# Layer-0 cross-attention scores: issuing even and odd head groups as interleaved pairs, with a new PSUM bank plan

A Trainium2 kernel in raw Bass, reviewed for correctness before it was run.

## The reference

~~~python
import numpy as np
import jax
import jax.numpy as jnp
def _softmax(x, axis=-1):
    return jax.nn.softmax(x, axis=axis)
def _gelu(x):
    return jax.nn.gelu(x, approximate=True)
def _silu(x):
    return jax.nn.silu(x)
def _sigmoid(x):
    return jax.nn.sigmoid(x)
def _layernorm(x, axis=-1, eps=1e-05):
    m = jnp.mean(x, axis=axis, keepdims=True)
    v = jnp.var(x, axis=axis, keepdims=True)
    return (x - m) / jnp.sqrt(v + eps)
def _scatter_add(tgt, idx, src, axis=0):
    return tgt.at[idx].add(src)
def _segment_sum(src, seg, n):
    return jax.ops.segment_sum(src, seg, n)
kernel_name = 'mk_flamingo_gated_d2_seqx_r8_74a391'
def setup_inputs(seed: int=0):
    np.random.seed(seed)
    _w = jnp.asarray
    def _rec_inputs():
        import jax
        import jax.numpy as jnp
        _rk = jax.random.key(seed)
        x = -0.0002928 + 1 * jax.random.normal(jax.random.fold_in(_rk, 1), (8, 128, 128), jnp.float32)
        _lenS = 128 - jax.random.randint(jax.random.fold_in(_rk, 7), (8,), 0, max(1, 128 // 4) + 1, jnp.int32)
        _lenS2 = 120 - jax.random.randint(jax.random.fold_in(_rk, 8), (8,), 0, max(1, 120 // 4) + 1, jnp.int32)
        _ctx_1024P = jax.random.normal(jax.random.fold_in(_rk, 11), (8, 16, 128), jnp.float32)
        _ctx_1024c = jax.random.dirichlet(jax.random.fold_in(_rk, 511), 0.3 * jnp.ones((16,), jnp.float32), (8, 120))
        _ctx_1024t = jnp.einsum('bsk,bkd->bsd', _ctx_1024c, _ctx_1024P)
        _ctx_1024t = _ctx_1024t * jax.lax.rsqrt(jnp.mean(jnp.square(_ctx_1024t)) + 1e-12) * 0.953939
        ctx_1024 = 4.13588e-05 + 0.999923 * (_ctx_1024t + 0.3 * jax.random.normal(jax.random.fold_in(_rk, 611), (8, 120, 128), jnp.float32))
        _g = jax.random.normal(jax.random.fold_in(_rk, 9001), (2, 2), jnp.float32)
        _g = jnp.sign(_g) * jnp.maximum(jnp.abs(_g), 1.0) + (_g == 0) * 1.0
        g_xattn = _g[0]
        g_ffn = _g[1]
        return (x, ctx_1024, g_xattn, g_ffn)
    x, ctx_1024, g_xattn, g_ffn = _rec_inputs()
    def _L0_xattn_setup():
        import jax, jax.numpy as jnp
        import numpy as np
        DIM = 128
        NUM_HEADS = 16
        DIM_HEAD = 64
        INNER = NUM_HEADS * DIM_HEAD
        SCALE = DIM_HEAD ** (-0.5)
        def _layernorm(x, gamma, beta, eps=1e-05):
            mu = jnp.mean(x, axis=-1, keepdims=True)
            var = jnp.mean(jnp.square(x - mu), axis=-1, keepdims=True)
            return (x - mu) * jax.lax.rsqrt(var + eps) * gamma + beta
        key = jax.random.key(seed)
        ks = jax.random.split(key, 8)
        B, SQ, SK = (2, 256, 512)
        x = jax.random.normal(ks[0], (B, SQ, DIM), dtype=jnp.float32)
        context = jax.random.normal(ks[1], (B, SK, DIM), dtype=jnp.float32)
        ln_gamma = jnp.ones((DIM,), jnp.float32)
        ln_beta = jnp.zeros((DIM,), jnp.float32)
        w_q = jax.random.normal(ks[2], (DIM, INNER), dtype=jnp.float32) / np.sqrt(DIM)
        w_kv = jax.random.normal(ks[3], (DIM, 2 * INNER), dtype=jnp.float32) / np.sqrt(DIM)
        w_out = jax.random.normal(ks[4], (INNER, DIM), dtype=jnp.float32) / np.sqrt(INNER)
        b_out = jnp.zeros((DIM,), jnp.float32)
        gate = jnp.array([0.5], jnp.float32)
        return {'x': x, 'context': context, 'ln_gamma': ln_gamma, 'ln_beta': ln_beta, 'w_q': w_q, 'w_kv': w_kv, 'w_out': w_out, 'b_out': b_out, 'gate': gate}
    _L0_xattn_all = _L0_xattn_setup()
    _L0_xattn_in = {k: v for k, v in _L0_xattn_all.items() if k in ('ln_gamma', 'ln_beta', 'w_q', 'w_kv', 'w_out', 'b_out', 'gate')}
    del _L0_xattn_all
    def _L0_ffn_setup():
        import jax, jax.numpy as jnp
        import numpy as np
        B, T, C = (4, 256, 128)
        E, H, K = (8, 256, 2)
        key = jax.random.key(seed)
        ks = jax.random.split(key, 7)
        s_in = 1.0 / np.sqrt(C)
        s_hid = 1.0 / np.sqrt(H)
        return {'x': jax.random.normal(ks[0], (B, T, C), dtype=jnp.float32), 'gate_w': jax.random.uniform(ks[1], (C, E), jnp.float32, -s_in, s_in), 'gate_b': jnp.zeros((E,), jnp.float32), 'w1': jax.random.uniform(ks[2], (E, C, H), jnp.float32, -s_in, s_in), 'b1': jax.random.uniform(ks[3], (E, H), jnp.float32, -s_in, s_in), 'w2': jax.random.uniform(ks[4], (E, H, C), jnp.float32, -s_hid, s_hid), 'b2': jax.random.uniform(ks[5], (E, C), jnp.float32, -s_hid, s_hid)}
    _L0_ffn_all = _L0_ffn_setup()
    _L0_ffn_in = {k: v for k, v in _L0_ffn_all.items() if k in ('gate_w', 'gate_b', 'w1', 'b1', 'w2', 'b2')}
    del _L0_ffn_all
    def _L1_xattn_setup():
        import jax, jax.numpy as jnp
        import numpy as np
        DIM = 128
        key = jax.random.key(seed)
        ks = jax.random.split(key, 8)
        B, Sx, Sy, D = (4, 256, 256, DIM)
        s = 1.0 / np.sqrt(D)
        return {'x': jax.random.normal(ks[0], (B, Sx, D), jnp.float32), 'y': jax.random.normal(ks[1], (B, Sy, D), jnp.float32), 'Wq': jax.random.normal(ks[2], (D, D), jnp.float32) * s, 'bq': jnp.zeros((D,), jnp.float32), 'Wk': jax.random.normal(ks[3], (D, D), jnp.float32) * s, 'bk': jnp.zeros((D,), jnp.float32), 'Wv': jax.random.normal(ks[4], (D, D), jnp.float32) * s, 'bv': jnp.zeros((D,), jnp.float32)}
    _L1_xattn_all = _L1_xattn_setup()
    _L1_xattn_in = {k: v for k, v in _L1_xattn_all.items() if k in ('Wq', 'bq', 'Wk', 'bk', 'Wv', 'bv')}
    del _L1_xattn_all
    def _L1_ffn_setup():
        import jax, jax.numpy as jnp
        import numpy as np
        B, T, C = (2, 64, 128)
        I = 512
        E = 8
        K = 2
        key = jax.random.key(seed)
        ks = jax.random.split(key, 8)
        s = 0.02
        return {'x': jax.random.normal(ks[0], (B, T, C), jnp.float32), 'Wr1': jax.random.normal(ks[1], (C, C // 4), jnp.float32) * s, 'br1': jnp.zeros((C // 4,), jnp.float32), 'Wr2': jax.random.normal(ks[2], (C // 4, E), jnp.float32) * s, 'br2': jnp.zeros((E,), jnp.float32), 'Ws1': jax.random.normal(ks[3], (C, I), jnp.float32) * s, 'bs1': jnp.zeros((I,), jnp.float32), 'Ws2': jax.random.normal(ks[4], (I, C), jnp.float32) * s, 'bs2': jnp.zeros((C,), jnp.float32), 'We1': jax.random.normal(ks[5], (E, C, I), jnp.float32) * s, 'be1': jnp.zeros((E, I), jnp.float32), 'We2': jax.random.normal(ks[6], (E, I, C), jnp.float32) * s, 'be2': jnp.zeros((E, C), jnp.float32)}
    _L1_ffn_all = _L1_ffn_setup()
    _L1_ffn_in = {k: v for k, v in _L1_ffn_all.items() if k in ('Wr1', 'br1', 'Wr2', 'br2', 'Ws1', 'bs1', 'Ws2', 'bs2', 'We1', 'be1', 'We2', 'be2')}
    del _L1_ffn_all
    return {'x': x, 'ctx_1024': ctx_1024, 'g_xattn': g_xattn, 'g_ffn': g_ffn, 'L0_xattn_ln_gamma': _L0_xattn_in['ln_gamma'], 'L0_xattn_ln_beta': _L0_xattn_in['ln_beta'], 'L0_xattn_w_q': _L0_xattn_in['w_q'], 'L0_xattn_w_kv': _L0_xattn_in['w_kv'], 'L0_xattn_w_out': _L0_xattn_in['w_out'], 'L0_xattn_b_out': _L0_xattn_in['b_out'], 'L0_xattn_gate': _L0_xattn_in['gate'], 'L0_ffn_gate_w': _L0_ffn_in['gate_w'], 'L0_ffn_gate_b': _L0_ffn_in['gate_b'], 'L0_ffn_w1': _L0_ffn_in['w1'], 'L0_ffn_b1': _L0_ffn_in['b1'], 'L0_ffn_w2': _L0_ffn_in['w2'], 'L0_ffn_b2': _L0_ffn_in['b2'], 'L1_xattn_Wq': _L1_xattn_in['Wq'], 'L1_xattn_bq': _L1_xattn_in['bq'], 'L1_xattn_Wk': _L1_xattn_in['Wk'], 'L1_xattn_bk': _L1_xattn_in['bk'], 'L1_xattn_Wv': _L1_xattn_in['Wv'], 'L1_xattn_bv': _L1_xattn_in['bv'], 'L1_ffn_Wr1': _L1_ffn_in['Wr1'], 'L1_ffn_br1': _L1_ffn_in['br1'], 'L1_ffn_Wr2': _L1_ffn_in['Wr2'], 'L1_ffn_br2': _L1_ffn_in['br2'], 'L1_ffn_Ws1': _L1_ffn_in['Ws1'], 'L1_ffn_bs1': _L1_ffn_in['bs1'], 'L1_ffn_Ws2': _L1_ffn_in['Ws2'], 'L1_ffn_bs2': _L1_ffn_in['bs2'], 'L1_ffn_We1': _L1_ffn_in['We1'], 'L1_ffn_be1': _L1_ffn_in['be1'], 'L1_ffn_We2': _L1_ffn_in['We2'], 'L1_ffn_be2': _L1_ffn_in['be2']}
def reference(x, ctx_1024, g_xattn, g_ffn, L0_xattn_ln_gamma, L0_xattn_ln_beta, L0_xattn_w_q, L0_xattn_w_kv, L0_xattn_w_out, L0_xattn_b_out, L0_xattn_gate, L0_ffn_gate_w, L0_ffn_gate_b, L0_ffn_w1, L0_ffn_b1, L0_ffn_w2, L0_ffn_b2, L1_xattn_Wq, L1_xattn_bq, L1_xattn_Wk, L1_xattn_bk, L1_xattn_Wv, L1_xattn_bv, L1_ffn_Wr1, L1_ffn_br1, L1_ffn_Wr2, L1_ffn_br2, L1_ffn_Ws1, L1_ffn_bs1, L1_ffn_Ws2, L1_ffn_bs2, L1_ffn_We1, L1_ffn_be1, L1_ffn_We2, L1_ffn_be2):
    import jax
    import jax.numpy as jnp
    def _L0_xattn_ref(x, context, ln_gamma, ln_beta, w_q, w_kv, w_out, b_out, gate):
        import jax, jax.numpy as jnp
        import numpy as np
        DIM = 128
        NUM_HEADS = 16
        DIM_HEAD = 64
        INNER = NUM_HEADS * DIM_HEAD
        SCALE = DIM_HEAD ** (-0.5)
        def _layernorm(x, gamma, beta, eps=1e-05):
            mu = jnp.mean(x, axis=-1, keepdims=True)
            var = jnp.mean(jnp.square(x - mu), axis=-1, keepdims=True)
            return (x - mu) * jax.lax.rsqrt(var + eps) * gamma + beta
        B, SQ, _ = x.shape
        SK = context.shape[1]
        xn = _layernorm(x, ln_gamma, ln_beta)
        q = (xn @ w_q).reshape(B, SQ, NUM_HEADS, DIM_HEAD)
        kv = context @ w_kv
        k, v = jnp.split(kv, 2, axis=-1)
        k = k.reshape(B, SK, NUM_HEADS, DIM_HEAD)
        v = v.reshape(B, SK, NUM_HEADS, DIM_HEAD)
        scores = jnp.einsum('bqhd,bkhd->bhqk', q * SCALE, k)
        attn = jax.nn.softmax(scores, axis=-1)
        out = jnp.einsum('bhqk,bkhd->bqhd', attn, v).reshape(B, SQ, INNER)
        out = out @ w_out + b_out
        return out * jnp.tanh(gate[0])
    def _L0_ffn_ref(x, gate_w, gate_b, w1, b1, w2, b2):
        import jax, jax.numpy as jnp
        import numpy as np
        B, T, C = (4, 256, 128)
        E, H, K = (8, 256, 2)
        b, t, c = x.shape
        xf = x.reshape(b * t, c)
        logits = xf @ gate_w + gate_b
        probs = jax.nn.softmax(logits, axis=-1)
        gates, expert_idx = jax.lax.top_k(probs, K)
        h = jax.nn.relu(jnp.einsum('nc,ech->neh', xf, w1) + b1)
        expert_out = jnp.einsum('neh,ehc->nec', h, w2) + b2
        onehot = jax.nn.one_hot(expert_idx, E, dtype=xf.dtype)
        weights = jnp.einsum('nk,nke->ne', gates, onehot)
        out = jnp.einsum('ne,nec->nc', weights, expert_out)
        return out.reshape(b, t, c)
    def _L1_xattn_ref(x, y, Wq, bq, Wk, bk, Wv, bv):
        import jax, jax.numpy as jnp
        import numpy as np
        DIM = 128
        D = x.shape[-1]
        scale = jnp.sqrt(jnp.asarray(D, x.dtype))
        Q = jnp.einsum('bsd,de->bse', x, Wq) + bq
        K = jnp.einsum('btd,de->bte', y, Wk) + bk
        V = jnp.einsum('btd,de->bte', y, Wv) + bv
        scores = jnp.einsum('bse,bte->bst', Q, K) / scale
        probs = jax.nn.softmax(scores, axis=-1)
        out = jnp.einsum('bst,bte->bse', probs, V)
        return out
    def _L1_ffn_ref(x, Wr1, br1, Wr2, br2, Ws1, bs1, Ws2, bs2, We1, be1, We2, be2):
        import jax, jax.numpy as jnp
        import numpy as np
        B, T, C = (2, 64, 128)
        I = 512
        E = 8
        K = 2
        Bb, Tt, Cc = x.shape
        xf = x.reshape(-1, Cc)
        logits = jax.nn.relu(xf @ Wr1 + br1) @ Wr2 + br2
        gates = jax.nn.softmax(logits, axis=-1)
        tg, ti = jax.lax.top_k(gates, K)
        tg = jax.nn.softmax(tg / K, axis=-1)
        out = jax.nn.silu(xf @ Ws1 + bs1) @ Ws2 + bs2
        for e in range(E):
            h = jax.nn.silu(xf @ We1[e] + be1[e]) @ We2[e] + be2[e]
            w = jnp.sum(tg * (ti == e), axis=-1)
            out = out + w[:, None] * h
        return out.reshape(Bb, Tt, Cc)
    x = x + jnp.tanh(g_xattn[0]) * _L0_xattn_ref(_layernorm(x, axis=-1), ctx_1024, L0_xattn_ln_gamma, L0_xattn_ln_beta, L0_xattn_w_q, L0_xattn_w_kv, L0_xattn_w_out, L0_xattn_b_out, L0_xattn_gate)
    x = x + jnp.tanh(g_ffn[0]) * _L0_ffn_ref(_layernorm(x, axis=-1), L0_ffn_gate_w, L0_ffn_gate_b, L0_ffn_w1, L0_ffn_b1, L0_ffn_w2, L0_ffn_b2)
    x = x + jnp.tanh(g_xattn[1]) * _L1_xattn_ref(_layernorm(x, axis=-1), ctx_1024, L1_xattn_Wq, L1_xattn_bq, L1_xattn_Wk, L1_xattn_bk, L1_xattn_Wv, L1_xattn_bv)
    x = x + jnp.tanh(g_ffn[1]) * _L1_ffn_ref(_layernorm(x, axis=-1), L1_ffn_Wr1, L1_ffn_br1, L1_ffn_Wr2, L1_ffn_br2, L1_ffn_Ws1, L1_ffn_bs1, L1_ffn_Ws2, L1_ffn_bs2, L1_ffn_We1, L1_ffn_be1, L1_ffn_We2, L1_ffn_be2)
    return x
_drawn_inputs = setup_inputs
def setup_inputs(seed=0):
    import zlib
    import numpy as np
    out = dict(_drawn_inputs(seed))
    spreads = {'g_ffn': (-1.0, 0.6),
     'L0_xattn_ln_gamma': (1.0, 0.6),
     'L0_xattn_ln_beta': (0.0, 0.8),
     'L0_xattn_b_out': (0.0, 0.1),
     'L0_ffn_gate_b': (0.0, 0.406),
     'L1_xattn_bq': (0.0, 0.432),
     'L1_xattn_bk': (0.0, 0.8),
     'L1_xattn_bv': (0.0, 0.1),
     'L1_ffn_br1': (0.0, 0.436),
     'L1_ffn_br2': (0.0, 0.1),
     'L1_ffn_bs1': (0.0, 0.557),
     'L1_ffn_bs2': (0.0, 0.1),
     'L1_ffn_be1': (0.0, 0.717),
     'L1_ffn_be2': (0.0, 0.1)}
    factors = {'L0_ffn_b1': 8.0, 'L0_ffn_b2': 6.921}
    for name, (base, spread) in spreads.items():
        noise = np.random.default_rng([zlib.crc32(name.encode()), seed]).standard_normal(out[name].shape)
        drawn = base * np.exp(spread * noise) if base else spread * noise
        out[name] = jnp.asarray(drawn.astype(out[name].dtype))
    for name, factor in factors.items():
        out[name] = (out[name] * factor).astype(out[name].dtype)
    return out
~~~

## The kernel before

This version passed the check below.

Parts that the change does not touch are left out, as marked.

~~~python
import concourse.bass as bass
from concourse import mybir
from contextlib import ExitStack
F32 = mybir.dt.float32
F32R = mybir.dt.float32r
U32 = mybir.dt.uint32
ALU = mybir.AluOpType
ACT = mybir.ActivationFunctionType
AX = mybir.AxisListType.X
BANKS = 8
EPS = 1e-5
def flamingo_kernel(nc: bass.Bass, t, out: bass.AP):
    B, TOK, C = t["x"].shape
    SK = t["ctx_1024"].shape[1]
    INNER = t["L0_xattn_w_q"].shape[1]
    DH = 64
    H = INNER // DH
    CH = INNER // 128
    N = B * TOK
    HALF = N // 2
    HB = B // 2
    KHALF = HB * SK
    SCALE0 = float(DH) ** -0.5
    SCALE1 = float(C) ** -0.5
    E = t["L0_ffn_w1"].shape[0]
# ... lines 26 to 30 left out
    HG = 4
    GROUPS = H // HG
    STEPS = B * GROUPS
    LT, LPV, LY = 3, 4, 7
    X0, X0N = "x", "x normed"
    schedule = []
    def expert_units(n, p):
        count = E if n == 1 else E + 1
        return [(n, p, (e if n == 1 else (e - 1) % count)) for e in range(count)]
    def route_items(n, p):
        return [("logits", n, p), ("top", n, p), ("weights", n, p), ("wT", n, p), ("b2", n, p)]
# ... lines 42 to 46 left out
    def add_units(mine, between):
# ... lines 48 to 51 left out
        for n, p, e in mine:
            u = unit_at[(n, p, e)]
            schedule.extend(("up", n, p, e, c) for c in range(chunks_of[n]))
            some()
            if u:
# ... lines 57 to 65 left out
    schedule += [("cols",), ("xhat", X0N, 0), ("stats", X0N, 1), ("v0", 4, 0), ("v0", 4, 1)]
    schedule += [("split", "w_q", 0), ("xhat", X0N, 1), ("split", "w_q", 1)]
    schedule += [("v0", b, p) for b in range(5, B) for p in range(2)]
    for c in range(CH):
        schedule += [("k0", c, p) for p in range(2)]
        schedule += {3: [("xT", 0, 0)], 4: [("xT", 0, 1)], 7: [("xbias", 0)]}.get(c, [])
    schedule += [("q0", c, 0) for c in range(CH)]
    late_queries = ((0, 1, 2), (3, 4), (5, 6, 7))
    for i, chunks in enumerate(late_queries):
        schedule.append(("attend", i))
        schedule += [("q0", c, 1) for c in chunks]
    first_done = HB * GROUPS - 1 + LY + 1
    early = first_done - 5
    ahead = {early: ("stats", 1, (0, HB // 2)), early + 1: ("xhat", 1, (0, HB // 2))}
    spaced = dict(zip((0, 1, 4, 7, 8, 10, 12, 13), [("stats", 1, (HB // 2, HB)), ("xhat", 1, (HB // 2, HB)),
                                                   ("xT", 1, 0), *route_items(1, 0)]))
    tail = expert_units(1, 0)[:3]
    for i in range(len(late_queries), STEPS + LY):
        schedule.append(("attend", i))
        if 4 <= i < 4 + 2 * E and i % 2 == 0:
            schedule.append(("split", "w1", (i - 4) // 2))
        if i in ahead:
            schedule.append(ahead[i])
        if i - first_done in spaced:
            schedule.append(spaced[i - first_done])
        if i in (STEPS, STEPS + 2, STEPS + 4):
            add_units([tail.pop(0)], [])
    n_tail = 3 - len(tail)
    def with_gaps(items, after):
        return [part for item in items for part in ([[item], []] if item[0] in after else [[item]])]
    rest = add_units(expert_units(1, 0)[n_tail:], one_by_one(
        [("stats", 1, 1), ("xhat", 1, 1), ("k1", 0), ("xT", 1, 1), ("logits", 1, 1), ("top", 1, 1), ("v1", 0),
         ("weights", 1, 1), ("k1", 1), ("v1", 1), ("wT", 1, 1), ("b2", 1, 1)]))
    attend1 = {p: with_gaps(norm_items(2, p) + [("q1", p), ("s1", p), ("pT1", p), ("o1", p)], ("xhat", "s1"))
               for p in range(2)}
    into_ff1 = {p: with_gaps(norm_items(3, p) + [("xbias", 3, p), ("r1", p)] + route_items(3, p), ("xhat", "weights"))
                for p in range(2)}
    splits = [("split", "we1", e) for e in [E, *range(E)]]
    chain = [[]] + attend1[0] + into_ff1[0]
    chain = [(rest[k] if k < len(rest) else []) + items for k, items in enumerate(chain)]
    rest = add_units(expert_units(1, 1), [splits[k:k + 1] + items for k, items in enumerate(chain)])
    chain = [[]] + attend1[1] + into_ff1[1]
    rest = [(rest[k] if k < len(rest) else []) + items for k, items in enumerate(chain)]
    rest = add_units(expert_units(3, 0), rest)
    add_units(expert_units(3, 1), rest)
    schedule.append(("down", *units[-1]))
    def by_scalar(item):
        return item[0] == "v0" or item[2] == 1 or (item[0] == "q0" and item[1] % 2 == 1)
    fill_at = {}
    fills_of_bank = [0] * BANKS
    def plan(key, bank):
        fill_at[key] = (bank, fills_of_bank[bank])
        fills_of_bank[bank] += 1
    FILLS = ("ctxT", "cols", "v0", "k0", "xT", "q0", "logits", "wT", "b2", "k1", "v1", "q1", "s1", "pT1", "o1",
             "r1", "up")
    turn = 0
    step = -1
    for item in schedule:
        if item[0] in FILLS and 0 <= step < STEPS + LY - 1:
            spare = (4, 5, 7) if item[0] == "q0" else (0, 1) if item[0] == "up" else (7,)
            plan(item, spare[turn % len(spare)])
            turn += 1
        elif item[0] in FILLS:
            plan(item, turn % 6)
            turn += 1
        elif item[0] == "down":
            plan(item, 6 + unit_at[item[1:]] % 2)
        elif item[0] == "attend":
            i = step = item[1]
            if i < STEPS:
                plan(("s0", i), i % 2)
            if 0 <= i - LT < STEPS:
                plan(("pT0", i - LT), 2 + i % 2)
            if 0 <= i - LPV < STEPS and (i - LPV) % 2:
                plan(("o0", i - LPV), 4 + (i - LPV) // 2 % 2)
            if 0 <= i - LY < STEPS and (i - LY) % GROUPS == GROUPS - 1:
                plan(("y0", (i - LY) // GROUPS), 6)
    with ExitStack() as ctx:
        def sb(name, shape, dt=F32):
            return ctx.enter_context(nc.sbuf_tensor(f"{name}_sb", shape, dt))
        def sem(name):
            return ctx.enter_context(nc.semaphore(name))
        bank = [ctx.enter_context(nc.psum_tensor(f"bank{i}", [128, 512], F32)) for i in range(BANKS)]
        bank_full = [sem(f"bank_full{i}") for i in range(BANKS)]
        bank_read = [sem(f"bank_read{i}") for i in range(BANKS)]
        def ps(key):
            return bank[fill_at[key][0]]
        def full(key):
            return bank_full[fill_at[key][0]]
        def read(key):
            return bank_read[fill_at[key][0]]
        def wait_full(eng, key):
            b, n = fill_at[key]
            eng.wait_ge(bank_full[b], n + 1)
        def wait_read(eng, key):
            b, n = fill_at[key]
            eng.wait_ge(bank_read[b], n + 1)
        def open_bank(eng, key):
            b, n = fill_at[key]
            if n:
                eng.wait_ge(bank_read[b], n)
            return bank[b]
        x = sb("x", [128, B, C])
        ctx_tok = sb("ctx_tok", [SK, B, C])
        ctxT = sb("ctxT", [C, B * SK])
        xnT_hi, xnT_lo = sb("xnT_hi", [C, N], F32R), sb("xnT_lo", [C, N], F32R)
        xhat = sb("xhat", [128, B, C])
        xnT = sb("xnT", [C, N])
        w_q = sb("w_q", [C, INNER])
        w_kv = sb("w_kv", [C, 2 * INNER])
        w_out = sb("w_out", [128, CH, C])
        w1 = sb("w1", [C, E, HID0])
        w2 = sb("w2", [128, E, HC0, C])
        we2 = sb("we2", [128, E + 1, HC1, C])
        wqkv1 = sb("wqkv1", [C, 3, C])
        gate_w = sb("gate_w", [C, E])
        wr1 = sb("wr1", [C, R1])
        wr2 = sb("wr2", [R1, E])
        b2_0 = sb("b2_0", [E, C])
        b2_1 = sb("b2_1", [E, C])
        ROW_B1, ROW_BE1, ROW_BS1 = 0, E * HC0, E * HC0 + E * HC1
        ROW_G = ROW_BS1 + HC1
        ROWS = ROW_G + 5
        col_rows = sb("col_rows", [ROWS, 128])
        cols = sb("cols", [128, ROWS])
        GAMMA, BETA, BQ, BK, BR1 = range(ROW_G, ROW_G + 5)
        b_out_row = sb("b_out_row", [128, C])
        bv_row = sb("bv_row", [SK, C])
        bs2_row = sb("bs2_row", [128, C])
        gate_b_row = sb("gate_b_row", [128, E])
# ... lines 196 to 217 left out
        with ExitStack() as turn1:
            def sb1(name, shape, dt=F32):
                return turn1.enter_context(nc.sbuf_tensor(f"{name}_sb", shape, dt))
# ... lines 221 to 225 left out
        hot = sb("hot", [128, 2, B, E])
        pT0_own = sb("pT0_own", [SK, 2, HG, 128])
        p0_ring = sb("p0", [128, 4, HG, SK])
        negmax = sb("negmax", [128, 2, HG])
        sum0 = sb("sum0", [128, 2, HG])
        recip0 = sb("recip0", [128, 2, HG])
        p0 = [p0_ring[:, (i + 2) % 4] for i in range(4)]
        with ExitStack() as turn1:
            w_v_hi, w_v_lo = sb1("w_v_hi", [C, INNER], F32R), sb1("w_v_lo", [C, INNER], F32R)
            w_k_hi, w_k_lo = sb1("w_k_hi", [C, INNER], F32R), sb1("w_k_lo", [C, INNER], F32R)
        with ExitStack() as turn1:
            qT = sb1("qT", [128, CH, N])
            kT = sb1("kT", [128, CH, B * SK])
            v0 = sb1("v0", [SK, B, H, DH])
        we1 = sb("we1", [C, E + 1, HID1])
        we1_hi, we1_lo = sb("we1_hi", [C, E + 1, HID1], F32R), sb("we1_lo", [C, E + 1, HID1], F32R)
# ... lines 242 to 286 left out
        def split_cols(name, i):
            width = HID0 if name == "w1" else 512
            return slice(width * i, width * (i + 1))
        def half_of(p):
# ... lines 291 to 296 left out
        LOAD_COUNT = {"cols": 8, "rows": 4, "gates": 3, "router": 5, "wqkv1": 3, "we1": 2, "we2": 2}
# ... lines 298 to 301 left out
        def _(sp):
# ... lines 303 to 327 left out
            load(we2[:, E], t["L1_ffn_Ws2"].rearrange("(k p) c -> p k c", p=128), "we2")
            wait_full(sp, ("s0", STEPS - 1))
            wait_full(sp, ("o0", STEPS - 1))
            load(we1[:, 0:E, :], t["L1_ffn_We1"].rearrange("e c h -> c e h"), "we1")
            load(we1[:, E, :], t["L1_ffn_Ws1"], "we1")
# ... lines 333 to 339 left out
        def _(pool):
# ... lines 341 to 366 left out
            for item in schedule:
                if item[0] == "split":
# ... lines 369 to 375 left out
                    if item == ("split", "w_q", 1):
                        for load_args in late[:4]:
                            load(*load_args)
                elif item[0] == "attend" and 0 <= item[1] - 1 < STEPS:
                    j = item[1] - 1
                    pool.wait_ge(recip_ready, j + 1)
                    nc.gpsimd.tensor_tensor(p0[j % 4], p0[j % 4], recip0[:, j % 2, :].unsqueeze(2)
                                            .broadcast_to([128, HG, SK]), ALU.mult).then_inc(probs_ready, 1)
                    if 8 <= j < len(late) + 4:
                        load(*late[j - 4])
# ... lines 386 to 393 left out
        def _(act):
# ... lines 395 to 399 left out
            for item in schedule:
# ... lines 401 to 407 left out
                elif kind == "v0":
                    _, b, p = item
                    copy_out(item, v0[:, b, H // 2 * p:H // 2 * (p + 1), 0:DH],
                             ps(item)[0:SK, :].rearrange("p (h d) -> p h d", d=DH))
                elif kind == "k0" and item[2] == 1:
                    if not gates_done:
                        gates_done = True
                        wait_loaded(act, "gates")
                        nc.scalar.activation(tanhs[:], gates[:], ACT.Tanh).then_inc(tanh_ready, 1)
                    copy_out(item, kT[:, item[1], KHALF:2 * KHALF], ps(item)[:, 0:KHALF])
                elif kind == "q0" and by_scalar(item):
                    _, c, p = item
                    copy_out(item, qT[:, c, HALF * p:HALF * (p + 1)], ps(item)[:, :])
                elif kind == "attend":
                    i = item[1]
                    j = i - LT
                    if 0 <= j < STEPS:
                        if j >= 4:
                            wait_full(act, ("o0", (j - 4) | 1))
                        copy_out(("pT0", j), pT0[j % 4],
                                 ps(("pT0", j))[0:SK, :].rearrange("p (h q) -> p h q", h=HG))
                    j = i - LPV
                    if 0 <= j < STEPS and j % 2:
                        b, half = j // GROUPS, (j % GROUPS) // 2
                        if b >= 2:
                            wait_full(act, ("y0", b - 2))
                        copy_out(("o0", j), oT[:, b % 2, half * CH // 2:(half + 1) * CH // 2, :],
                                 ps(("o0", j))[:, :].rearrange("p (c q) -> p c q", q=128))
                    if i < STEPS:
                        wait_read(act, ("s0", i))
                        nc.scalar.activation(p0[i % 4], p0[i % 4], ACT.Exp, scale=SCALE0) \
                            .then_inc(exps0_ready, 1)
                elif kind == "logits":
# ... lines 441 to 443 left out
                    nc.scalar.activation(probs[:, bs], logits[:, bs], ACT.Exp).then_inc(router_exp, 1)
                elif kind == "top" and item[1] == 3:
                    bs = half_of(item[2])
                    shifted += 1
# ... lines 448 to 457 left out
                elif kind == "r1":
                    p = item[1]
                    wait_full(act, item)
                    nc.scalar.activation(r1T[:, HALF * p:HALF * (p + 1)], ps(item)[0:R1, :], ACT.Relu,
                                         bias=cols[0:R1, BR1:BR1 + 1]).then_inc(read(item), 1)
                elif kind == "up":
                    _, n, p, e, c = item
                    u = unit_at[(n, p, e)]
# ... lines 466 to 468 left out
                    if n == 1:
                        col = ROW_B1 + e * HC0 + c
                    else:
                        col = (ROW_BE1 + e * HC1 if e < E else ROW_BS1) + c
                    nc.scalar.activation(hT[:, u % 2, c, :], ps(item)[:, :], ACT.Relu if n == 1 else ACT.Silu,
                                         bias=cols[:, col:col + 1]).then_inc(read(item), 1)
        @block.vector
        def _(dve):
# ... lines 477 to 487 left out
            def attend(i):
                if i < STEPS:
                    key = ("s0", i)
                    s = ps(key)[:, 0:HG * SK].rearrange("p (h k) -> p h k", h=HG)
                    wait_full(dve, key)
                    link(nc.vector.tensor_reduce(negmax[:, i % 2, :], s, AX, ALU.max))
                    if i >= 4:
                        wait_full(dve, ("pT0", i - 4))
                    nc.vector.tensor_tensor(p0[i % 4], s, negmax[:, i % 2, :].unsqueeze(2)
                                            .broadcast_to([128, HG, SK]), ALU.subtract).then_inc(read(key), 1)
                j = i - 1
                if 0 <= j < STEPS:
                    dve.wait_ge(exps0_ready, j + 1)
                    link(nc.vector.tensor_reduce(sum0[:, j % 2, :], p0[j % 4], AX, ALU.add))
# ... lines 502 to 504 left out
                j = i - LY
                if 0 <= j < STEPS and j % GROUPS == GROUPS - 1:
                    b = j // GROUPS
                    key = ("y0", b)
# ... lines 509 to 518 left out
            for item in schedule:
# ... lines 520 to 535 left out
                elif kind == "cols":
                    copy_out(item, cols[:], ps(item)[:, 0:ROWS])
                elif kind == "k0" and item[2] == 0:
                    copy_out(item, kT[:, item[1], 0:KHALF], ps(item)[:, 0:KHALF])
                elif kind == "q0" and not by_scalar(item):
                    copy_out(item, qT[:, item[1], 0:HALF], ps(item)[:, :])
                elif kind == "stats":
                    _, n, p = item
                    src = xhat if n == X0N else x
                    bs = half_of(p)
                    for b in range(bs.start, bs.stop):
# ... lines 547 to 552 left out
                elif kind == "xhat":
                    _, n, p = item
                    src = xhat if n == X0N else x
                    norms += 1
                    dve.wait_ge(rstd_ready, norms)
# ... lines 558 to 560 left out
                    if n == X0:
                        link(last)
                    else:
                        last.then_inc(xhat_ready, 1)
                elif kind == "xT":
# ... lines 566 to 568 left out
                    if n == 0:
                        wait_read(dve, ("cols",))
                        nc.vector.tensor_scalar(dst, ps(item)[:, :], cols[:, GAMMA:GAMMA + 1],
                                                cols[:, BETA:BETA + 1], ALU.mult, ALU.add).then_inc(read(item), 1)
                    else:
                        nc.vector.tensor_copy(dst, ps(item)[:, :]).then_inc(read(item), 1)
                    if n in split_turn:
# ... lines 576 to 578 left out
                elif kind == "xbias":
                    if item[1] == 0:
# ... lines 581 to 583 left out
                        bias, gate, bs = b_out_row, gA[:, 0:1], slice(0, B)
                    else:
                        wait_loaded(dve, "rows")
                        bias, gate, bs = bs2_row, tanhs[:, 3:4], half_of(item[2])
# ... lines 588 to 592 left out
                elif kind == "logits":
                    _, n, p = item
                    bs = half_of(p)
                    lg = ps(item)[:, 0:HB * E].rearrange("p (b e) -> p b e", e=E)
                    bias = (gate_b_row if n == 1 else br2_row)[:].unsqueeze(1).broadcast_to([128, HB, E])
                    wait_full(dve, item)
                    nc.vector.tensor_tensor(logits[:, bs], lg, bias, ALU.add).then_inc(read(item), 1)
# ... lines 600 to 622 left out
                elif kind == "weights":
# ... lines 624 to 631 left out
                    if n == 3:
# ... lines 633 to 636 left out
                        link(nc.vector.tensor_tensor(topw[:, bs, 1], topw[:, bs, 0], small[:, bs], ALU.mult))
                    tw = topw if n == 3 else top
                    for k in range(2):
                        last = nc.vector.tensor_tensor(hot[:, k, bs], hot[:, k, bs],
                                                       tw[:, bs, k:k + 1].broadcast_to([128, HB, E]), ALU.mult)
                    link(last)
                    link(nc.vector.tensor_tensor(wts[:, bs], hot[:, 0, bs], hot[:, 1, bs], ALU.add))
                    gate = tanhs[:, 2:3] if n == 1 else tanhs[:, 3:4]
                    nc.vector.tensor_scalar(wts[:, bs], wts[:, bs], gate, None, ALU.mult).then_inc(weights_ready, 1)
                    weight_sets += 1
# ... lines 647 to 652 left out
                    wait_full(dve, item)
                    nc.vector.tensor_tensor(xs, ps(item)[:, :], xs, ALU.add).then_inc(read(item), 1)
                    wait_read(dve, item)
                elif kind == "k1":
                    p = item[1]
                    wait_full(dve, item)
                    nc.vector.tensor_scalar(k1T[:, KHALF * p:KHALF * (p + 1)], ps(item)[:, 0:KHALF],
                                            cols[:, BK:BK + 1], None, ALU.add).then_inc(read(item), 1)
                elif kind == "v1":
                    wait_full(dve, item)
                    nc.vector.tensor_tensor(v1[:, half_of(item[1]), :],
                                            ps(item)[0:SK, :].rearrange("p (b c) -> p b c", c=C),
                                            bv_row[:].unsqueeze(1).broadcast_to([SK, HB, C]), ALU.add) \
                        .then_inc(read(item), 1)
                elif kind == "q1":
                    p = item[1]
                    wait_full(dve, item)
                    nc.vector.tensor_scalar(q1T[:, HALF * p:HALF * (p + 1)], ps(item)[:, :],
                                            cols[:, BQ:BQ + 1], None, ALU.add).then_inc(read(item), 1)
                elif kind == "s1":
                    bs = half_of(item[1])
                    s = ps(item)[:, 0:KHALF].rearrange("p (b k) -> p b k", b=HB)
                    wait_full(dve, item)
                    link(nc.vector.tensor_reduce(small[:, bs], s, AX, ALU.max))
                    nc.vector.tensor_tensor(p1[:, bs, :], s, small[:, bs].unsqueeze(2)
                                            .broadcast_to([128, HB, SK]), ALU.subtract).then_inc(read(item), 1)
                elif kind == "o1":
                    bs = half_of(item[1])
                    probs1 += HB
                    dve.wait_ge(probs1_ready, probs1)
                    link(nc.vector.reciprocal(small[:, bs], psum1[:, bs]))
                    link(nc.vector.tensor_scalar(small[:, bs], small[:, bs], tanhs[:, 1:2], None, ALU.mult))
                    wait_full(dve, item)
                    for i, b in enumerate(range(bs.start, bs.stop)):
                        last = nc.vector.scalar_tensor_tensor(out=x[:, b, :], in0=ps(item)[:, C * i:C * (i + 1)],
                                                              scalar=small[:, b:b + 1], in1=x[:, b, :],
                                                              op0=ALU.mult, op1=ALU.add)
                    last.then_inc(read(item), 1)
                    wait_read(dve, item)
                elif kind == "down":
                    _, n, p, e = item
                    final = item[1:] == units[-1]
                    wait_full(dve, item)
                    for i, b in enumerate(range(HB * p, HB * (p + 1))):
                        w = wts[:, b, e:e + 1] if e < E else tanhs[:, 3:4]
                        last = nc.vector.scalar_tensor_tensor(out=x[:, b, :], in0=ps(item)[:, C * i:C * (i + 1)],
                                                              scalar=w, in1=x[:, b, :], op0=ALU.mult, op1=ALU.add)
                        if final:
                            last.then_inc(x_ready, 1)
                    if not final:
                        last.then_inc(read(item), 1)
                        wait_read(dve, item)
        @block.tensor
        def _(pe):
            def attend(i):
                if i < STEPS:
                    key = ("s0", i)
                    b, g = i // GROUPS, i % GROUPS
                    dst = open_bank(pe, key)
                    r0 = DH * (g % 2)
                    for j in range(HG):
                        c = (g // 2) * HG + j
                        if b % HB == 0:
                            wait_read(pe, ("q0", c, b // HB))
                            wait_read(pe, ("k0", c, b // HB))
                        last = nc.tensor.matmul(dst[:, SK * j:SK * (j + 1)], qT[r0:r0 + DH, c, 128 * b:128 * (b + 1)],
                                                kT[r0:r0 + DH, c, SK * b:SK * (b + 1)], start=True, stop=True)
                    last.then_inc(full(key), 1)
                m = i - LT
                if 0 <= m < STEPS:
                    key = ("pT0", m)
                    dst = open_bank(pe, key)
                    pe.wait_ge(probs_ready, m + 1)
                    for j in range(HG):
                        last = nc.tensor.transpose(dst[0:SK, 128 * j:128 * (j + 1)], p0[m % 4][:, j, :], ident[:])
                    last.then_inc(full(key), 1)
                m = i - LPV
                if 0 <= m < STEPS and m % 2:
                    key = ("o0", m)
                    b, half = m // GROUPS, (m % GROUPS) // 2
                    dst = open_bank(pe, key)
                    for k in range(2):
                        wait_read(pe, ("pT0", m - k))
                    if half == 0:
                        wait_read(pe, ("v0", b, 0))
                        wait_read(pe, ("v0", b, 1))
                    for j in range(HG):
                        for odd in range(2):
                            last = nc.tensor.matmul(dst[DH * odd:DH * (odd + 1), 128 * j:128 * (j + 1)],
                                                    v0[:, b, 2 * (half * HG + j) + odd, :],
                                                    pT0[(m - 1 + odd) % 4][:, j, :], start=True, stop=True)
                    last.then_inc(full(key), 1)
                m = i - LY
                if 0 <= m < STEPS and m % GROUPS == GROUPS - 1:
                    b = m // GROUPS
                    key = ("y0", b)
                    dst = open_bank(pe, key)
                    if b == 0:
                        wait_loaded(pe, "w_out")
                    wait_read(pe, ("o0", m))
                    wait_read(pe, ("o0", m - 2))
                    for c in range(CH):
                        last = nc.tensor.matmul(dst[:, 0:C], oT[:, b % 2, c, :], w_out[:, c, :],
                                                start=(c == 0), stop=(c == CH - 1))
                    last.then_inc(full(key), 1)
            seen = set()
            def first(name):
                if name not in seen:
                    seen.add(name)
                    wait_loaded(pe, name)
            def product(dst, lhsT, rhs, cols_l, cols_r):
                (lh, ll), (rh, rl) = lhsT, rhs
                nc.tensor.matmul(dst, lh[:, cols_l], rl[:, cols_r], start=True, stop=False)
                nc.tensor.matmul(dst, lh[:, cols_l], rh[:, cols_r], start=False, stop=False)
                return nc.tensor.matmul(dst, ll[:, cols_l], rh[:, cols_r], start=False, stop=True)
            ctx_parts = (ctxT_hi, ctxT_lo)
            xn_parts = (xnT_hi, xnT_lo)
            xhats = weight_sets = 0
            probs1 = 0
            pe.wait_ge(ident_ready, 1)
            for item in schedule:
                kind = item[0]
                key = item
                if kind == "attend":
                    attend(item[1])
                    continue
                if kind == "xhat" and item[1] != X0:
                    xhats += 1
                if item not in fill_at:
                    continue
                dst = open_bank(pe, item)
                if kind == "ctxT":
                    first(f"ctx_{item[1]}")
                    for i in range(HB):
                        last = nc.tensor.transpose(dst[:, SK * i:SK * (i + 1)], ctx_tok[:, HB * item[1] + i, :],
                                                   ident[0:SK, 0:SK])
                elif kind == "cols":
                    first("cols")
                    last = nc.tensor.transpose(dst[:, 0:ROWS], col_rows[:], ident[0:ROWS, 0:ROWS])
                elif kind == "v0":
                    _, b, p = item
                    first("w_v")
                    wait_read(pe, ("ctxT", b // HB))
                    if b < 2:
                        last = nc.tensor.matmul(dst[0:SK, :], ctxT[:, SK * b:SK * (b + 1)],
                                                w_kv[:, INNER + 512 * p:INNER + 512 * (p + 1)],
                                                start=True, stop=True)
                    else:
                        pe.wait_ge(lo_ready_dve, p + 1)
                        pe.wait_ge(ctx_split, b // HB + 1)
# ... lines 803 to 810 left out
                elif kind == "xT":
                    _, n, p = item
                    pe.wait_ge(xhat_ready, xhats)
                    for i in range(HB):
                        last = nc.tensor.transpose(dst[:, 128 * i:128 * (i + 1)], xhat[:, HB * p + i, :], ident[:])
                elif kind == "q0":
                    _, c, p = item
                    first("w_q")
# ... lines 819 to 822 left out
                elif kind == "logits":
                    _, n, p = item
                    first("router")
                    wait_read(pe, ("xT", n, p) if n == 1 else ("r1", p))
                    src, w = (xnT, gate_w) if n == 1 else (r1T, wr2)
                    for i in range(HB):
                        b = HB * p + i
                        last = nc.tensor.matmul(dst[:, E * i:E * (i + 1)], src[:, 128 * b:128 * (b + 1)], w[:],
                                                start=True, stop=True)
                elif kind == "wT":
                    p = item[2]
                    weight_sets += 1
                    pe.wait_ge(weights_ready, weight_sets)
                    for i in range(HB):
                        last = nc.tensor.transpose(dst[0:E, 128 * i:128 * (i + 1)], wts[:, HB * p + i, :], ident[:])
                elif kind == "b2":
                    _, n, p = item
                    wait_read(pe, ("wT", n, p))
                    for i in range(HB):
                        b = HB * p + i
                        last = nc.tensor.matmul(dst[:, C * i:C * (i + 1)], wtsT[:, 128 * b:128 * (b + 1)],
                                                (b2_0 if n == 1 else b2_1)[:], start=True, stop=True)
                elif kind == "k1":
                    p = item[1]
                    first("wqkv1")
                    last = nc.tensor.matmul(dst[:, 0:KHALF], wqkv1[:, 1, :], ctxT[:, KHALF * p:KHALF * (p + 1)],
                                            start=True, stop=True)
                elif kind == "v1":
                    first("wqkv1")
                    for i in range(HB):
                        b = HB * item[1] + i
                        last = nc.tensor.matmul(dst[0:SK, C * i:C * (i + 1)], ctxT[:, SK * b:SK * (b + 1)],
                                                wqkv1[:, 2, :], start=True, stop=True)
                elif kind == "q1":
                    p = item[1]
                    wait_read(pe, ("xT", 2, p))
                    last = nc.tensor.matmul(dst[:, :], wqkv1[:, 0, :], xnT[:, HALF * p:HALF * (p + 1)],
                                            start=True, stop=True)
                elif kind == "s1":
                    p = item[1]
                    wait_read(pe, ("q1", p))
                    wait_read(pe, ("k1", p))
                    for i in range(HB):
                        b = HB * p + i
                        last = nc.tensor.matmul(dst[:, SK * i:SK * (i + 1)], q1T[:, 128 * b:128 * (b + 1)],
                                                k1T[:, SK * b:SK * (b + 1)], start=True, stop=True)
                elif kind == "pT1":
                    for i in range(HB):
                        probs1 += 1
                        pe.wait_ge(probs1_ready, probs1)
                        last = nc.tensor.transpose(dst[0:SK, 128 * i:128 * (i + 1)], p1[:, HB * item[1] + i, :],
                                                   ident[:])
                elif kind == "o1":
# ... lines 876 to 878 left out
                    for i in range(HB):
                        b = HB * p + i
                        last = nc.tensor.matmul(dst[:, C * i:C * (i + 1)], pT1[:, b, :], v1[:, b, :],
                                                start=True, stop=True)
                elif kind == "r1":
                    p = item[1]
                    first("router")
                    wait_read(pe, ("xT", 3, p))
                    last = nc.tensor.matmul(dst[0:R1, :], wr1[:], xnT[:, HALF * p:HALF * (p + 1)],
                                            start=True, stop=True)
                elif kind == "up":
                    _, n, p, e, c = item
                    pe.wait_ge(x_split, split_turn[n] + p + 1)
                    if n == 1:
                        pe.wait_ge(lo_ready_pool, 4 + e + 1)
                        at = HID0 * e + 128 * c
                    else:
                        pe.wait_ge(lo_ready_pool, 4 + E + (e + 1) % (E + 1) + 1)
                        at = HID1 * e + 128 * c
                    last = product(dst[:, :], parts["w1" if n == 1 else "we1"][1:], xn_parts, slice(at, at + 128),
                                   slice(HALF * p, HALF * (p + 1)))
                elif kind == "down":
                    _, n, p, e = item
                    first("w2" if n == 1 else "we2")
                    wb = w2 if n == 1 else we2
                    chunks = chunks_of[n]
                    for c in range(chunks):
                        wait_read(pe, ("up", n, p, e, c))
                    slot = unit_at[(n, p, e)] % 2
                    for i in range(HB):
                        for c in range(chunks):
                            last = nc.tensor.matmul(dst[:, C * i:C * (i + 1)], hT[:, slot, c, 128 * i:128 * (i + 1)],
                                                    wb[:, e, c, :], start=(c == 0), stop=(c == chunks - 1))
                last.then_inc(full(item), 1)
_OUT = ((8, 128, 128), "float32")
def kernel(**inputs):
# ... lines 915 to 920 left out
    for name, value in inputs.items():
        a = _np.ascontiguousarray(value)
        arrays[f"in_{name}"] = a
        tensors[name] = nc.dram_tensor(f"in_{name}", a.shape, _mybir.dt.from_np(a.dtype),
                                       kind="ExternalInput").ap()
    out = nc.dram_tensor("out_0", _OUT[0], _mybir.dt.from_np(_np.dtype(_OUT[1])), kind="ExternalOutput").ap()
# ... lines 927 to 930 left out
~~~

## The change

The score matmuls contract over only 64 rows, so each uses half of the PE array. The change issues steps `i` and `i + 1` together at even `i`, alternating partitions 0-63 and 64-127, so that neighbouring matmuls sit in different row groups and can overlap. Each step of a pair gets its own PSUM bank. Scores rotate over banks 0, 1, 5 and 7, `o0` keeps bank 4, and bank 6 takes `y0` and the small fills of the attention phase.

~~~diff
--- before.py
+++ after.py
@@ -117,13 +117,14 @@
         fill_at[key] = (bank, fills_of_bank[bank])
         fills_of_bank[bank] += 1
     FILLS = ("ctxT", "cols", "v0", "k0", "xT", "q0", "logits", "wT", "b2", "k1", "v1", "q1", "s1", "pT1", "o1",
              "r1", "up")
+    S0_BANKS = (0, 1, 5, 7)
     turn = 0
     step = -1
     for item in schedule:
         if item[0] in FILLS and 0 <= step < STEPS + LY - 1:
-            spare = (4, 5, 7) if item[0] == "q0" else (0, 1) if item[0] == "up" else (7,)
+            spare = (4, 6) if item[0] == "q0" else (0, 1) if item[0] == "up" else (6,)
             plan(item, spare[turn % len(spare)])
             turn += 1
         elif item[0] in FILLS:
             plan(item, turn % 6)
@@ -131,14 +132,15 @@
         elif item[0] == "down":
             plan(item, 6 + unit_at[item[1:]] % 2)
         elif item[0] == "attend":
             i = step = item[1]
-            if i < STEPS:
-                plan(("s0", i), i % 2)
+            if i < STEPS and i % 2 == 0:
+                plan(("s0", i), S0_BANKS[i % 4])
+                plan(("s0", i + 1), S0_BANKS[i % 4 + 1])
             if 0 <= i - LT < STEPS:
                 plan(("pT0", i - LT), 2 + i % 2)
             if 0 <= i - LPV < STEPS and (i - LPV) % 2:
-                plan(("o0", i - LPV), 4 + (i - LPV) // 2 % 2)
+                plan(("o0", i - LPV), 4)
             if 0 <= i - LY < STEPS and (i - LY) % GROUPS == GROUPS - 1:
                 plan(("y0", (i - LY) // GROUPS), 6)
     with ExitStack() as ctx:
         def sb(name, shape, dt=F32):
@@ -704,21 +706,23 @@
                         wait_read(dve, item)
         @block.tensor
         def _(pe):
             def attend(i):
-                if i < STEPS:
-                    key = ("s0", i)
+                if i < STEPS and i % 2 == 0:
                     b, g = i // GROUPS, i % GROUPS
-                    dst = open_bank(pe, key)
-                    r0 = DH * (g % 2)
+                    dst = [open_bank(pe, ("s0", i)), open_bank(pe, ("s0", i + 1))]
                     for j in range(HG):
                         c = (g // 2) * HG + j
                         if b % HB == 0:
                             wait_read(pe, ("q0", c, b // HB))
                             wait_read(pe, ("k0", c, b // HB))
-                        last = nc.tensor.matmul(dst[:, SK * j:SK * (j + 1)], qT[r0:r0 + DH, c, 128 * b:128 * (b + 1)],
-                                                kT[r0:r0 + DH, c, SK * b:SK * (b + 1)], start=True, stop=True)
-                    last.then_inc(full(key), 1)
+                        for odd in range(2):
+                            r0 = DH * odd
+                            last = nc.tensor.matmul(dst[odd][:, SK * j:SK * (j + 1)],
+                                                    qT[r0:r0 + DH, c, 128 * b:128 * (b + 1)],
+                                                    kT[r0:r0 + DH, c, SK * b:SK * (b + 1)], start=True, stop=True)
+                            if j == HG - 1:
+                                last.then_inc(full(("s0", i + odd)), 1)
                 m = i - LT
                 if 0 <= m < STEPS:
                     key = ("pT0", m)
                     dst = open_bank(pe, key)
~~~

## The check

The check is the build for the chip, then a run in the instruction-level simulator with its race detector on. The run must end, and the outputs must be finite and agree with the reference within bounds. The ways it can end:

A. it passes
B. a data race: two accesses to the same memory (SBUF, PSUM or DRAM) that nothing orders, a PSUM bank conflict among them
C. a semaphore race: a wait that different increments can meet, or an increment or clear that is not ordered with a wait and can change what the wait sees
D. deadlock or hang: instructions wait on each other for ever, whether the build finds the cycle, the simulator stops, or the run times out
E. NaN or inf turns up in an output or on the way
F. wrong values: finite, but they differ from the reference by more than the check allows
G. a read of memory that was never written or still holds another tile's data, or an access out of bounds
H. the build refuses the kernel: no space, an operand or instruction that the hardware rules do not allow, or a check of the builder such as low-precision accumulation
I. the chip stops the program with an error

## The review, before the run

**Indices.** STEPS = 32 and GROUPS = 4, so steps `i` and `i + 1` (even `i`) share `b` and `g // 2`. `r0 = DH * odd` equals the old `DH * (g % 2)`. `S0_BANKS[i % 4]` gives banks 0,1 or 5,7. Step 31 is planned and issued at 30. Safe.

**Bank counts.** `plan` runs in schedule order and PE opens banks in that order. Each fill has one full increment and, the final `down` apart, one read increment. `open_bank` waits for every earlier read, so increments on a bank are serialised even where ACT and DVE both read it, as on bank 6 (`q0` by ACT, `y0` by DVE). Safe.

**Deadlock.** Only `s0(i+1)` is now filled one slot before its reader. The next fill of its bank is `s0(i+5)` at slot `i+4`, or an `up`/`down` after slot 31. DVE slot `i+1` waits for `pT0(i-3)`, which PE issues in slot `i`. `o0(m)` on bank 4 waits for ACT's read of `o0(m-2)`, two slots earlier. On bank 6, `y0` falls at slots 10, 14, …, 38, with `xT` after 27, `logits` after 30, `down` after 34, `wT` after 35 and `b2` after 36. Each is read at its own schedule position. No cycle.

**PSUM collisions.** The Trainium skill's PSUM page says two row tiles must not write one bank and quadrant at once. The paired matmuls use different banks. `start=True` clears written bits only in its own bank, and each score matmul is a complete group. Safe.

**Late reload.** SP waits for `s0(31)` and `o0(31)` before loading `we1`. Together they still follow every read of `qT`, `kT` and `v0`. Safe.

**Least trust: the first writes of `p0`.** `hot`, `pT0_own` and `p0_ring` are allocated after a closed `turn1` stack, so they reuse the bytes of whatever it held. Those lines are not shown, but the rotation `p0_ring[:, (i + 2) % 4]` tells much. Steps 0 and 1 use ring slots 2 and 3; ring slots 0 and 1 wait until steps 2 and 3. That matters only if the lower bytes hold something live beyond `attend(0)`.

The candidates are the operands of the late `q0(c, 1)` products. `xnT_hi/lo` are allocated outside this stack, which leaves the split `w_q`, whose allocation is among the hidden lines.

Suppose `w_q_hi` and `w_q_lo` come first in that region, 4096 bytes per partition each. `hot` takes 512 bytes and `pT0_own` 4096, so `p0_ring` starts at 4608, in slots of 1920 bytes.
- `p0[2]` is 4608-6528, or `w_q_lo` columns 128-607: chunks 1 to 4.
- `p0[3]` is 6528-8448, or columns 608-1023: the end of chunk 4 and chunks 5 to 7.

This matches `late_queries = ((0, 1, 2), (3, 4), (5, 6, 7))`: chunks up to 4 finish before step 2 and the rest before step 3.

DVE's only guard on the first `p0[i]` write is `wait_full(dve, key)` on `s0(i)`; the `pT0` wait begins at `i >= 4`. Formerly PE issued `s0(3)` in `attend(3)`, after `q0(5..7, 1)`, so a full `s0(3)` bank proved those weight reads done. Now `s0(3)` is issued in `attend(2)`, ahead of those three queries.

DVE at step 3 needs `s0(3)` full, and step 2 needed `exps0_ready >= 2`. ACT gives that at slot 1, before it copies `q0(3, 1)`. ACT copies all `q0(c, 1)`, so DVE waits on none of them. Nothing orders DVE's write of `p0[3]` after PE's reads of `w_q_lo` for chunks 5 to 7.

The overlap is also likely in time: those PE fills need banks 4 and 6 back from ACT. `p0[2]` stays safe, because `s0(2)` still follows chunks 3 and 4. `pT0_own` stays safe too, because `pT0(0)` is still in `attend(3)`.

**Numerics.** The products and their operands are unchanged. The same overlap could give wrong queries, but the race detector should report first.

Chances: A 0.14, B 0.77, C 0.02, D 0.02, E 0.01, F 0.02, G 0.01, H 0.01, I 0.00.
Forecast: B.

## The result

The version read memory that it had not written, or went out of bounds.

~~~text
RuntimeError: Attempt to read data for sbuf tensor w_q_lo_sb (id: 57) accessed memory that's potentially conflicting with
  - p0_sb (line 147, 
~~~

## The repair

A later version passed the same check. Against the failing version:

~~~diff
--- before.py
+++ after.py
@@ -64,19 +64,19 @@
     schedule += [("split", "w_k", 0), ("xhat", X0, 0), ("stats", X0, 1), ("v0", 2, 0), ("v0", 2, 1)]
     schedule += [("stats", X0N, 0), ("split", "w_k", 1), ("xhat", X0, 1), ("v0", 3, 0), ("v0", 3, 1)]
     schedule += [("cols",), ("xhat", X0N, 0), ("stats", X0N, 1), ("v0", 4, 0), ("v0", 4, 1)]
     schedule += [("split", "w_q", 0), ("xhat", X0N, 1), ("split", "w_q", 1)]
     schedule += [("v0", b, p) for b in range(5, B) for p in range(2)]
     for c in range(CH):
         schedule += [("k0", c, p) for p in range(2)]
         schedule += {3: [("xT", 0, 0)], 4: [("xT", 0, 1)], 7: [("xbias", 0)]}.get(c, [])
     schedule += [("q0", c, 0) for c in range(CH)]
-    late_queries = ((0, 1, 2), (3, 4), (5, 6, 7))
+    late_queries = ((0, 1, 2, 3), (4, 5, 6, 7))
     for i, chunks in enumerate(late_queries):
         schedule.append(("attend", i))
         schedule += [("q0", c, 1) for c in chunks]
     first_done = HB * GROUPS - 1 + LY + 1
     early = first_done - 5
     ahead = {early: ("stats", 1, (0, HB // 2)), early + 1: ("xhat", 1, (0, HB // 2))}
     spaced = dict(zip((0, 1, 4, 7, 8, 10, 12, 13), [("stats", 1, (HB // 2, HB)), ("xhat", 1, (HB // 2, HB)),
                                                    ("xT", 1, 0), *route_items(1, 0)]))
     tail = expert_units(1, 0)[:3]
~~~

## Why

**The fault.** The change moves the matmuls of odd score steps one slot earlier on PE. It does so with `if i < STEPS and i % 2 == 0:` and `dst = [open_bank(pe, ("s0", i)), open_bank(pe, ("s0", i + 1))]`. A full bank for `("s0", 3)` had also served, without saying so, as proof that PE was done with the late query weights. After the move it no longer proves that.

The tool names the two tensors: a read of `w_q_lo_sb` touches memory in conflict with `p0_sb`. So `p0_ring` reuses bytes of the low part of the split `w_q`. The allocation of `w_q_lo` and the lines of the `q0` products are left out above, but PE's `q0` products are the natural readers.

**PE order.** With `late_queries = ((0, 1, 2), (3, 4), (5, 6, 7))`:
- Before: `attend(2)` with `s0(2)`, then `q0` chunks 5 to 7 of half 1, then `attend(3)` with `s0(3)`.
- After: `attend(2)` with `s0(2)` and `s0(3)`, then chunks 5 to 7.

**DVE side.** As printed, the wait that could cover chunks 5 to 7 before the first write of `p0[3]` is `wait_full(dve, key)` on `s0(3)`, since the `pT0` wait needs `i >= 4`. `by_scalar` gives every `q0` item of half 1 to ACT, so DVE waits directly on none of them there; its earlier wait on `exps0_ready` covers ACT's copies of chunks 0 to 2 but not those of chunks 5 to 7.

**Why the read comes late.** Chunks 5, 6 and 7 alternate over banks 4 and 6, so chunk 7 takes chunk 5's bank. PE must wait until ACT has copied chunk 5, and ACT does that only after its `Exp` of step 2. That `Exp` needs DVE's subtract of step 2. DVE needs none of those ACT copies before it writes `p0[3]`, so the write can land first. The weight read then falls on bytes held by `p0`.

**Which write.** The passing versions point to it by elimination.
- `p0[0]` is guarded by `s0(0)`, which precedes every late query in all three versions.
- `p0[1]` lost its place behind chunks 0 to 2 as well, because `s0(1)` moved into `attend(0)`. The repair leaves it there and passes.
- `p0[2]` is guarded by `s0(2)`, behind chunks 0 to 4, in both the version before and the failing one.
- `p0[3]` is the only first write whose guard the change weakened and the repair restored.

From step 4 on, DVE's writes of the ring wait for `pT0(0)` or a later transpose, which PE issues in `attend(3)` or later, after all late queries.

**The repair.** Its one changed line is `late_queries = ((0, 1, 2, 3), (4, 5, 6, 7))`. The loop over the remaining steps starts at `len(late_queries)`, now 2. PE therefore runs all eight late queries before `attend(2)`, which issues `s0(2)` and `s0(3)`. PE matmuls complete in program order (the Trainium skill's TensorE page), so a full `s0(3)` bank again proves the weight reads finished.

This is a cure: the wait that was already there covers the reads once more. Removing the third group is what matters. Moving chunk 3 into the first group looks unnecessary for the fault; `((0, 1, 2), (3, 4, 5, 6, 7))` should order the reads equally well (not run). The repair touches neither the bank plan nor the paired matmuls.

**Not settled.** The message is cut off after `p0_sb (line 147, ` and may list more tensors. The byte layout is not printed, nor which chunk's read was refused.

## On a chip

Yes, it could do harm. If DVE's write lands first, PE multiplies by score values in place of low weight parts, and queries of batches 4 to 7 come out wrong without an error. This rests on the missing wait in the code and on the Trainium skill's big-picture page, which says engines run independently and unsynchronised access to the same memory is a real hazard; no chip run is shown.

## The review in hindsight

The review found the cause and chose the wrong letter. The deciding step was "a full `s0(3)` bank proved those weight reads done", followed by the count showing that `s0(3)` is now issued in `attend(2)`, ahead of chunks 5 to 7. It named `w_q_lo` and `p0[3]`; the tool then reported `w_q_lo_sb` and `p0_sb`, without a ring slot.

The flaw is in the naming. "Nothing orders DVE's write of `p0[3]` after PE's reads" was taken straight to B, with G at 0.01. But `p0` and `w_q_lo` are two tensors allocated over the same bytes, one, it appears, after the other's stack has closed. In that case a late read of the old tensor can be refused as a read of memory that belongs to another tensor. The review had itself written that these buffers "reuse the bytes of whatever it held", so G deserved a real share.

It also left the weakened guard of `p0[1]` unmentioned. Under its assumed layout that slot (ring slot 3) starts at 10368, past the weights' end at 8192, so the conclusion held.

## What to carry to other kernels

When instructions are issued earlier on one engine, list everything their completion signal used to prove, including that earlier instructions of that engine had finished reading a buffer. Check in particular the first write of each buffer allocated over an older tensor's bytes, since ring waits such as `if i >= 4` do not cover it. A missing order between two tensors that share bytes can be reported as a read of another tensor's memory, not as a data race.
